# Reordering of independent work on the Pool, Scalar, Vector and Tensor engines: query-projection prologue, last attention batch, value projection and MLP weight splits

A Trainium2 kernel in raw Bass, reviewed for correctness before it was run.

## The reference

~~~python
import numpy as np
import jax
import jax.numpy as jnp
def _softmax(x, axis=-1):
    return jax.nn.softmax(x, axis=axis)
def _gelu(x):
    return jax.nn.gelu(x, approximate=True)
def _silu(x):
    return jax.nn.silu(x)
def _sigmoid(x):
    return jax.nn.sigmoid(x)
def _layernorm(x, axis=-1, eps=1e-05):
    m = jnp.mean(x, axis=axis, keepdims=True)
    v = jnp.var(x, axis=axis, keepdims=True)
    return (x - m) / jnp.sqrt(v + eps)
def _scatter_add(tgt, idx, src, axis=0):
    return tgt.at[idx].add(src)
def _segment_sum(src, seg, n):
    return jax.ops.segment_sum(src, seg, n)
kernel_name = 'mk_xattn_ffn_d1_seqx_r4_db1f3e'
def setup_inputs(seed: int=0):
    np.random.seed(seed)
    _w = jnp.asarray
    def _rec_inputs():
        import jax
        import jax.numpy as jnp
        _rk = jax.random.key(seed)
        x = -0.000125 + 0.9999 * jax.random.normal(jax.random.fold_in(_rk, 1), (32, 112, 512), jnp.float32)
        _lenS = 112 - jax.random.randint(jax.random.fold_in(_rk, 7), (32,), 0, max(1, 112 // 4) + 1, jnp.int32)
        _lenS2 = 375 - jax.random.randint(jax.random.fold_in(_rk, 8), (32,), 0, max(1, 375 // 4) + 1, jnp.int32)
        _ctx_2048P = jax.random.normal(jax.random.fold_in(_rk, 11), (32, 16, 512), jnp.float32)
        _ctx_2048c = jax.random.dirichlet(jax.random.fold_in(_rk, 511), 0.3 * jnp.ones((16,), jnp.float32), (32, 375))
        _ctx_2048t = jnp.einsum('bsk,bkd->bsd', _ctx_2048c, _ctx_2048P)
        _ctx_2048t = _ctx_2048t * jax.lax.rsqrt(jnp.mean(jnp.square(_ctx_2048t)) + 1e-12) * 0.953939
        ctx_2048 = 1.72703e-05 + 1.00003 * (_ctx_2048t + 0.3 * jax.random.normal(jax.random.fold_in(_rk, 611), (32, 375, 512), jnp.float32))
        return (x, ctx_2048)
    x, ctx_2048 = _rec_inputs()
    def _L0_xattn_setup():
        import jax, jax.numpy as jnp
        import numpy as np
        DIM = 512
        NH = 16
        HD = DIM // NH
        EPS = 1e-06
        IMG_LEN = 257
        def rms_norm(x, w, eps=EPS):
            xf = x.astype(jnp.float32)
            y = xf * jax.lax.rsqrt(jnp.mean(xf * xf, axis=-1, keepdims=True) + eps)
            return y.astype(x.dtype) * w
        def linear(x, w, b):
            return jnp.einsum('blc,oc->blo', x, w) + b
        def attention(q, k, v):
            scale = 1.0 / jnp.sqrt(jnp.asarray(HD, q.dtype))
            scores = jnp.einsum('bqhd,bkhd->bhqk', q, k) * scale
            probs = jax.nn.softmax(scores, axis=-1)
            return jnp.einsum('bhqk,bkhd->bqhd', probs, v)
        key = jax.random.key(seed)
        ks = jax.random.split(key, 12)
        B, L = (2, 2048)
        s = 0.02
        inp = {'x': jax.random.normal(ks[0], (B, L, DIM), jnp.float32), 'context': jax.random.normal(ks[1], (B, 769, DIM), jnp.float32), 'q_w': jax.random.normal(ks[2], (DIM, DIM), jnp.float32) * s, 'q_b': jnp.zeros((DIM,), jnp.float32), 'k_w': jax.random.normal(ks[3], (DIM, DIM), jnp.float32) * s, 'k_b': jnp.zeros((DIM,), jnp.float32), 'v_w': jax.random.normal(ks[4], (DIM, DIM), jnp.float32) * s, 'v_b': jnp.zeros((DIM,), jnp.float32), 'k_img_w': jax.random.normal(ks[5], (DIM, DIM), jnp.float32) * s, 'k_img_b': jnp.zeros((DIM,), jnp.float32), 'v_img_w': jax.random.normal(ks[6], (DIM, DIM), jnp.float32) * s, 'v_img_b': jnp.zeros((DIM,), jnp.float32), 'o_w': jax.random.normal(ks[7], (DIM, DIM), jnp.float32) * s, 'o_b': jnp.zeros((DIM,), jnp.float32), 'norm_q_w': jnp.ones((DIM,), jnp.float32), 'norm_k_w': jnp.ones((DIM,), jnp.float32), 'norm_k_img_w': jnp.ones((DIM,), jnp.float32)}
        return inp
    _L0_xattn_all = _L0_xattn_setup()
    _L0_xattn_in = {k: v for k, v in _L0_xattn_all.items() if k in ('q_w', 'q_b', 'k_w', 'k_b', 'v_w', 'v_b', 'k_img_w', 'k_img_b', 'v_img_w', 'v_img_b', 'o_w', 'o_b', 'norm_q_w', 'norm_k_w', 'norm_k_img_w')}
    del _L0_xattn_all
    def _L0_ffn_setup():
        import jax, jax.numpy as jnp
        import numpy as np
        CAPACITY = 0.125
        HEAD_DIM = 128
        N_HEADS = 16
        N_KV_HEADS = 8
        ROPE_THETA = 10000.0
        EPS = 1e-06
        def _rms_norm(x, w):
            return x * jax.lax.rsqrt(jnp.mean(x * x, axis=-1, keepdims=True) + EPS) * w
        def _rotate_half(t):
            h = t.shape[-1] // 2
            return jnp.concatenate([-t[..., h:], t[..., :h]], axis=-1)
        key = jax.random.key(seed)
        ks = jax.random.split(key, 12)
        B, T, D = (4, 1024, 512)
        I = 2048
        s = 0.02
        return {'hidden_states': jax.random.normal(ks[0], (B, T, D), jnp.float32), 'w_router': jax.random.normal(ks[1], (D,), jnp.float32) * s, 'wq': jax.random.normal(ks[2], (D, N_HEADS * HEAD_DIM), jnp.float32) * s, 'bq': jnp.zeros((N_HEADS * HEAD_DIM,), jnp.float32), 'wk': jax.random.normal(ks[3], (D, N_KV_HEADS * HEAD_DIM), jnp.float32) * s, 'bk': jnp.zeros((N_KV_HEADS * HEAD_DIM,), jnp.float32), 'wv': jax.random.normal(ks[4], (D, N_KV_HEADS * HEAD_DIM), jnp.float32) * s, 'bv': jnp.zeros((N_KV_HEADS * HEAD_DIM,), jnp.float32), 'wo': jax.random.normal(ks[5], (N_HEADS * HEAD_DIM, D), jnp.float32) * s, 'w_gate': jax.random.normal(ks[6], (D, I), jnp.float32) * s, 'w_up': jax.random.normal(ks[7], (D, I), jnp.float32) * s, 'w_down': jax.random.normal(ks[8], (I, D), jnp.float32) * s, 'ln1_w': jnp.ones((D,), jnp.float32), 'ln2_w': jnp.ones((D,), jnp.float32)}
    _L0_ffn_all = _L0_ffn_setup()
    _L0_ffn_in = {k: v for k, v in _L0_ffn_all.items() if k in ('w_router', 'wq', 'bq', 'wk', 'bk', 'wv', 'bv', 'wo', 'w_gate', 'w_up', 'w_down', 'ln1_w', 'ln2_w')}
    del _L0_ffn_all
    return {'x': x, 'ctx_2048': ctx_2048, 'L0_xattn_q_w': _L0_xattn_in['q_w'], 'L0_xattn_q_b': _L0_xattn_in['q_b'], 'L0_xattn_k_w': _L0_xattn_in['k_w'], 'L0_xattn_k_b': _L0_xattn_in['k_b'], 'L0_xattn_v_w': _L0_xattn_in['v_w'], 'L0_xattn_v_b': _L0_xattn_in['v_b'], 'L0_xattn_k_img_w': _L0_xattn_in['k_img_w'], 'L0_xattn_k_img_b': _L0_xattn_in['k_img_b'], 'L0_xattn_v_img_w': _L0_xattn_in['v_img_w'], 'L0_xattn_v_img_b': _L0_xattn_in['v_img_b'], 'L0_xattn_o_w': _L0_xattn_in['o_w'], 'L0_xattn_o_b': _L0_xattn_in['o_b'], 'L0_xattn_norm_q_w': _L0_xattn_in['norm_q_w'], 'L0_xattn_norm_k_w': _L0_xattn_in['norm_k_w'], 'L0_xattn_norm_k_img_w': _L0_xattn_in['norm_k_img_w'], 'L0_ffn_w_router': _L0_ffn_in['w_router'], 'L0_ffn_wq': _L0_ffn_in['wq'], 'L0_ffn_bq': _L0_ffn_in['bq'], 'L0_ffn_wk': _L0_ffn_in['wk'], 'L0_ffn_bk': _L0_ffn_in['bk'], 'L0_ffn_wv': _L0_ffn_in['wv'], 'L0_ffn_bv': _L0_ffn_in['bv'], 'L0_ffn_wo': _L0_ffn_in['wo'], 'L0_ffn_w_gate': _L0_ffn_in['w_gate'], 'L0_ffn_w_up': _L0_ffn_in['w_up'], 'L0_ffn_w_down': _L0_ffn_in['w_down'], 'L0_ffn_ln1_w': _L0_ffn_in['ln1_w'], 'L0_ffn_ln2_w': _L0_ffn_in['ln2_w']}
def reference(x, ctx_2048, L0_xattn_q_w, L0_xattn_q_b, L0_xattn_k_w, L0_xattn_k_b, L0_xattn_v_w, L0_xattn_v_b, L0_xattn_k_img_w, L0_xattn_k_img_b, L0_xattn_v_img_w, L0_xattn_v_img_b, L0_xattn_o_w, L0_xattn_o_b, L0_xattn_norm_q_w, L0_xattn_norm_k_w, L0_xattn_norm_k_img_w, L0_ffn_w_router, L0_ffn_wq, L0_ffn_bq, L0_ffn_wk, L0_ffn_bk, L0_ffn_wv, L0_ffn_bv, L0_ffn_wo, L0_ffn_w_gate, L0_ffn_w_up, L0_ffn_w_down, L0_ffn_ln1_w, L0_ffn_ln2_w):
    import jax
    import jax.numpy as jnp
    def _L0_xattn_ref(x, context, q_w, q_b, k_w, k_b, v_w, v_b, k_img_w, k_img_b, v_img_w, v_img_b, o_w, o_b, norm_q_w, norm_k_w, norm_k_img_w):
        import jax, jax.numpy as jnp
        import numpy as np
        DIM = 512
        NH = 16
        HD = DIM // NH
        EPS = 1e-06
        IMG_LEN = 257
        def rms_norm(x, w, eps=EPS):
            xf = x.astype(jnp.float32)
            y = xf * jax.lax.rsqrt(jnp.mean(xf * xf, axis=-1, keepdims=True) + eps)
            return y.astype(x.dtype) * w
        def linear(x, w, b):
            return jnp.einsum('blc,oc->blo', x, w) + b
        def attention(q, k, v):
            scale = 1.0 / jnp.sqrt(jnp.asarray(HD, q.dtype))
            scores = jnp.einsum('bqhd,bkhd->bhqk', q, k) * scale
            probs = jax.nn.softmax(scores, axis=-1)
            return jnp.einsum('bhqk,bkhd->bqhd', probs, v)
        B, L, _ = x.shape
        ctx_img = context[:, :IMG_LEN]
        ctx_txt = context[:, IMG_LEN:]
        q = rms_norm(linear(x, q_w, q_b), norm_q_w).reshape(B, L, NH, HD)
        k = rms_norm(linear(ctx_txt, k_w, k_b), norm_k_w).reshape(B, -1, NH, HD)
        v = linear(ctx_txt, v_w, v_b).reshape(B, -1, NH, HD)
        k_img = rms_norm(linear(ctx_img, k_img_w, k_img_b), norm_k_img_w).reshape(B, -1, NH, HD)
        v_img = linear(ctx_img, v_img_w, v_img_b).reshape(B, -1, NH, HD)
        img_x = attention(q, k_img, v_img)
        txt_x = attention(q, k, v)
        out = (txt_x + img_x).reshape(B, L, DIM)
        return linear(out, o_w, o_b)
    def _L0_ffn_ref(hidden_states, w_router, wq, bq, wk, bk, wv, bv, wo, w_gate, w_up, w_down, ln1_w, ln2_w):
        import jax, jax.numpy as jnp
        import numpy as np
        CAPACITY = 0.125
        HEAD_DIM = 128
        N_HEADS = 16
        N_KV_HEADS = 8
        ROPE_THETA = 10000.0
        EPS = 1e-06
        def _rms_norm(x, w):
            return x * jax.lax.rsqrt(jnp.mean(x * x, axis=-1, keepdims=True) + EPS) * w
        def _rotate_half(t):
            h = t.shape[-1] // 2
            return jnp.concatenate([-t[..., h:], t[..., :h]], axis=-1)
        B, T, D = hidden_states.shape
        k = max(1, int(T * CAPACITY))
        scores = jnp.einsum('btd,d->bt', hidden_states, w_router)
        _, idx = jax.lax.top_k(scores, k)
        idx = jnp.sort(idx, axis=-1)
        b = jnp.arange(B)[:, None]
        sel = hidden_states[b, idx]
        sel_scores = scores[b, idx]
        S = B * k
        x = sel.reshape(S, D)
        pos = idx.reshape(S)
        inv_freq = 1.0 / ROPE_THETA ** (jnp.arange(0, HEAD_DIM, 2, dtype=jnp.float32) / HEAD_DIM)
        ang = pos.astype(jnp.float32)[:, None] * inv_freq
        cos = jnp.concatenate([jnp.cos(ang), jnp.cos(ang)], axis=-1)[:, None, :]
        sin = jnp.concatenate([jnp.sin(ang), jnp.sin(ang)], axis=-1)[:, None, :]
        h = _rms_norm(x, ln1_w)
        q = (h @ wq + bq).reshape(S, N_HEADS, HEAD_DIM)
        kk = (h @ wk + bk).reshape(S, N_KV_HEADS, HEAD_DIM)
        v = (h @ wv + bv).reshape(S, N_KV_HEADS, HEAD_DIM)
        q = q * cos + _rotate_half(q) * sin
        kk = kk * cos + _rotate_half(kk) * sin
        rep = N_HEADS // N_KV_HEADS
        kk = jnp.repeat(kk, rep, axis=1)
        v = jnp.repeat(v, rep, axis=1)
        att = jnp.einsum('shd,thd->hst', q, kk) / np.sqrt(HEAD_DIM)
        causal = jnp.tril(jnp.ones((S, S), bool))
        att = jnp.where(causal[None], att, jnp.finfo(att.dtype).min)
        att = jax.nn.softmax(att, axis=-1)
        attn_out = jnp.einsum('hst,thd->shd', att, v).reshape(S, N_HEADS * HEAD_DIM) @ wo
        x1 = x + attn_out
        h2 = _rms_norm(x1, ln2_w)
        mlp = jax.nn.silu(h2 @ w_gate) * (h2 @ w_up) @ w_down
        processed = x1 + mlp
        gate = jax.nn.sigmoid(sel_scores).reshape(S, 1)
        gated = gate * processed + (1.0 - gate) * x
        output = hidden_states.at[b, idx].set(gated.reshape(B, k, D))
        return output
    x = x + _L0_xattn_ref(_layernorm(x, axis=-1), ctx_2048, L0_xattn_q_w, L0_xattn_q_b, L0_xattn_k_w, L0_xattn_k_b, L0_xattn_v_w, L0_xattn_v_b, L0_xattn_k_img_w, L0_xattn_k_img_b, L0_xattn_v_img_w, L0_xattn_v_img_b, L0_xattn_o_w, L0_xattn_o_b, L0_xattn_norm_q_w, L0_xattn_norm_k_w, L0_xattn_norm_k_img_w)
    x = x + _L0_ffn_ref(_layernorm(x, axis=-1), L0_ffn_w_router, L0_ffn_wq, L0_ffn_bq, L0_ffn_wk, L0_ffn_bk, L0_ffn_wv, L0_ffn_bv, L0_ffn_wo, L0_ffn_w_gate, L0_ffn_w_up, L0_ffn_w_down, L0_ffn_ln1_w, L0_ffn_ln2_w)
    return x
_drawn_inputs = setup_inputs
def setup_inputs(seed=0):
    import zlib
    import numpy as np
    out = dict(_drawn_inputs(seed))
    spreads = {'L0_xattn_q_b': (0.0, 0.617),
     'L0_xattn_k_b': (0.0, 0.8),
     'L0_xattn_v_b': (0.0, 0.1),
     'L0_xattn_k_img_b': (0.0, 0.8),
     'L0_xattn_v_img_b': (0.0, 0.1),
     'L0_xattn_o_b': (0.0, 0.1),
     'L0_xattn_norm_q_w': (1.0, 0.6),
     'L0_xattn_norm_k_w': (1.0, 0.6),
     'L0_xattn_norm_k_img_w': (1.0, 0.6),
     'L0_ffn_bq': (0.0, 0.8),
     'L0_ffn_bk': (0.0, 0.8),
     'L0_ffn_bv': (0.0, 0.675),
     'L0_ffn_ln1_w': (1.0, 0.6),
     'L0_ffn_ln2_w': (1.0, 0.6)}
    factors = {'L0_ffn_w_router': 2.905,
     'L0_ffn_wq': 8.0,
     'L0_ffn_wk': 8.0,
     'L0_ffn_wv': 4.977,
     'L0_ffn_wo': 3.75,
     'L0_ffn_w_gate': 4.47,
     'L0_ffn_w_up': 4.384,
     'L0_ffn_w_down': 4.396}
    for name, (base, spread) in spreads.items():
        noise = np.random.default_rng([zlib.crc32(name.encode()), seed]).standard_normal(out[name].shape)
        drawn = base * np.exp(spread * noise) if base else spread * noise
        out[name] = jnp.asarray(drawn.astype(out[name].dtype))
    for name, factor in factors.items():
        out[name] = (out[name] * factor).astype(out[name].dtype)
    return out
~~~

## The kernel before

This version passed the check below.

Parts that the change does not touch are left out, as marked.

~~~python
from contextlib import ExitStack
import concourse.bass as bass
from concourse import mybir
ACT = mybir.ActivationFunctionType
ALU = mybir.AluOpType
AX = mybir.AxisListType
F32 = mybir.dt.float32
F32R = mybir.dt.float32r
BF16 = mybir.dt.bfloat16
B, L, D = 32, 112, 512
IMG, CTX = 257, 375
TXT = CTX - IMG
NH, HD = 16, 32
P = 128
KC = D // P
GH = P // HD
NG = NH // GH
IMG_MAIN = IMG - 1
TAIL = TXT
NKEY = CTX + 1
CHUNK_C = TXT + 1
CTXC = TXT + IMG_MAIN
TOK_ROWS = (L, TXT, P, P)
KEY_AT = (None, 0, TAIL + 1, TAIL + 1 + P)
LN_EPS, RMS_EPS = 1e-5, 1e-6
SCALE = HD ** -0.5
NT = B * L // P
CTX_PARTS = (slice(0, TXT), slice(TXT, CTXC))
CHUNKS = [(0, CHUNK_C), (CHUNK_C, P), (CHUNK_C + P, P)]
TOPK = max(1, int(L * 0.125))
S = B * TOPK
NC = S // L
BPC = B // NC
FH, FKV, FD = 16, 8, 128
FF = 2048
FC = FF // P
FSCALE = FD ** -0.5
HALF = FD // 2
LAG = 3
WARM = 16
MASKED = -1e30
FAR = 1000.0
EARLY = NC - 1
EARLY_B = EARLY * BPC
RANK_BANK = (None, 6, 0)
HEADS = [*range(FH, FH + FKV), *range(FH)]
NHEAD = FH + FKV
AMONG = LAG + 1
VALUE_TILES = [(half, c) for half in range(2) for c in range(EARLY)] + [(half, EARLY) for half in range(2)]
def build(nc, t, out):
    with ExitStack() as ctx:
        def sb(name, shape, dt=F32):
            return ctx.enter_context(nc.sbuf_tensor(name, shape, dt))
        def sem(name):
            return ctx.enter_context(nc.semaphore(name))
        ps = ctx.enter_context(nc.psum_tensor("ps", [P, 8, 512], F32))
        bank0, bank1 = ps[:, 0, :], ps[:, 1, :]
        vtail_dram = nc.dram_tensor("vtail_dram", (B, D), F32, kind="Internal").ap()
        q_dram = nc.dram_tensor("q_dram", (P, KC, B * L), F32, kind="Internal").ap()
        xh_dram = nc.dram_tensor("xh_dram", (B * L, 2 * D), F32, kind="Internal").ap()
# ... lines 61 to 80 left out
        def p1(name, shape, dt=F32):
            return phase1.enter_context(nc.sbuf_tensor(name, shape, dt))
        W = ["q", "k", "k_img", "v_img", "v", "o"]
# ... lines 84 to 102 left out
        cos_tab, sin_tab = (under_qT.enter_context(nc.sbuf_tensor(n, [L, P], F32)) for n in ("cos_tab", "sin_tab"))
        normed_last = under_qT.enter_context(nc.sbuf_tensor("normed_last", [L, D], F32))
# ... lines 105 to 112 left out
        def qp(name, shape, dt=F32):
            return q_phase.enter_context(nc.sbuf_tensor(name, shape, dt))
# ... lines 115 to 165 left out
        ring = [raw_weights.enter_context(nc.sbuf_tensor(f"ring{j}", [P, 4 * FF], F32)) for j in range(3)]
        raw_weights.close()
        over_v_img = ExitStack()
        over_v_img.enter_context(nc.sbuf_tensor("ring_front", [P, 6 * FF], F32))
        x_last = over_v_img.enter_context(nc.sbuf_tensor("x_last", [L, D], F32))
# ... lines 171 to 183 left out
        wo_hi = over_bv.enter_context(nc.sbuf_tensor("wo_hi", [P, 2, D], F32R))
# ... lines 185 to 189 left out
        over_hT = under_hT.enter_context(nc.sbuf_tensor("over_hT", [P, KC, S], F32))
# ... lines 191 to 193 left out
        hT_lo = over_normed.enter_context(nc.sbuf_tensor("hT_lo", [P, KC, S], F32R))
# ... lines 195 to 197 left out
        gate_junk = under_cos.enter_context(nc.sbuf_tensor("gate_junk", [L, D], F32))
# ... lines 199 to 202 left out
        qT = qk.enter_context(nc.sbuf_tensor("qT", [P, FH, S], F32))
        kT = qk.enter_context(nc.sbuf_tensor("kT", [P, FKV, S], F32))
        qk.close()
        over_q = ExitStack()
        attn_hi = over_q.enter_context(nc.sbuf_tensor("attn_hi", [P, FH, S], F32R))
        over_q.close()
        mlp = ExitStack()
        m_prod = mlp.enter_context(nc.sbuf_tensor("m_prod", [P, 2, S], F32))
        m_hi = mlp.enter_context(nc.sbuf_tensor("m_hi", [P, 3, S], F32R))
        m_lo = mlp.enter_context(nc.sbuf_tensor("m_lo", [P, 3, S], F32R))
        down_hi = mlp.enter_context(nc.sbuf_tensor("down_hi", [P, 4, D], F32R))
        rstd_row = mlp.enter_context(nc.sbuf_tensor("rstd_row", [P, S], F32))
        root_row = mlp.enter_context(nc.sbuf_tensor("root_row", [P, S], F32))
        mlp.enter_context(nc.sbuf_tensor("mlp_gap", [P, FH * S - 10 * S - 4 * D], F32))
        gate_up_hi = mlp.enter_context(nc.sbuf_tensor("gate_up_hi", [P, 3, 2, KC, P], F32R))
# ... lines 218 to 220 left out
        mid_raw = over_vals.enter_context(nc.sbuf_tensor("mid_raw", [P, KC, S], F32))
        mid_sq = over_vals.enter_context(nc.sbuf_tensor("mid_sq", [P, KC, S], F32))
# ... lines 223 to 233 left out
        attn_lo = over_cos_k.enter_context(nc.sbuf_tensor("attn_lo", [P, 2, S], F32R))
        over_cos_k.close()
        rotated = over_cos_k.enter_context(nc.sbuf_tensor("rotated", [P, 2, S], F32))
# ... lines 237 to 255 left out
        q_bias_loaded, q_loaded = sem("q_bias_loaded"), sem("q_loaded")
        b0_full, b0_done, b1_full, b1_done = sem("b0_full"), sem("b0_done"), sem("b1_full"), sem("b1_done")
        mean_full, xT_lo_done = sem("mean_full"), sem("xT_lo_done")
        sq_done, rms_inv = sem("sq_done"), sem("rms_inv")
# ... lines 260 to 300 left out
        def key_slot(n, k):
            if k == 2:
                return b1_full, b1_done, bank1, 3 * n - 1 if not isinstance(n, int) or n else 0
            return b0_full, b0_done, bank0, 4 * n + k // 2
        def value_slot(n, k):
            if k == 1:
                return b1_full, b1_done, bank1, 3 * n if not isinstance(n, int) or n else 1
            return b0_full, b0_done, bank0, 4 * n + 2 + k // 2
        def o_slot(i):
            return 3 * i + 4 if not isinstance(i, int) or i < B - 1 else 3 * B - 1
# ... lines 311 to 318 left out
        PIECES = 2 * len(W)
        PIECE_AT = {5 * j // 2: j + 2 for j in range(PIECES - 2)}
# ... lines 321 to 327 left out
        def _(sp):
# ... lines 329 to 354 left out
            def pre():
# ... lines 356 to 370 left out
                for k in range(NT + 2):
                    if k + 4 < NT:
                        sp.wait_ge(xT_lo_done, k + 1)
                        sp.wait_ge(ln1_step, 2 * k + 1)
                        load_x(k + 4)
                    if k in PIECE_AT:
                        sp.wait_ge(piece_hi, 2 * PIECE_AT[k] - 2)
                        sp.wait_ge(piece_lo, PIECE_AT[k] - 1)
                        load_piece(PIECE_AT[k])
                    if k == 9:
                        load_rows(((nq_row, "norm_q_w"), (w_txt[:], "norm_k_w"), (w_img[:], "norm_k_img_w")), norms_loaded)
# ... lines 382 to 454 left out
        def _(pool):
# ... lines 456 to 493 left out
            def pre():
                nc.gpsimd.memset(ident[:], 0.0)
                nc.gpsimd.memset(later[:], 1.0).then_inc(consts_zeroed, 1)
                pool.wait_ge(consts_zeroed, 1)
                nc.gpsimd.affine_select(out=ident[:], in_=ident[:], compare_op=ALU.not_equal, fill=1.0, base=0,
                                        pattern=[[-1, P]], channel_multiplier=1)
                nc.gpsimd.affine_select(out=later[:], in_=later[:], compare_op=ALU.is_ge, fill=0.0, base=-1,
                                        pattern=[[1, L]], channel_multiplier=-1)
                nc.gpsimd.memset(top[0][:], 0.0)
# ... lines 503 to 515 left out
                for k in range(NT + 1):
# ... lines 517 to 527 left out
                    if k == 25:
# ... lines 529 to 531 left out
                        pool.wait_ge(consts2, 1)
                        nc.gpsimd.affine_select(out=causal[:], in_=causal[:], compare_op=ALU.is_ge, fill=MASKED, base=0,
                                                pattern=[[-1, L]], channel_multiplier=1)
                        nc.gpsimd.affine_select(out=ident_bf[:], in_=ident_bf[:], compare_op=ALU.not_equal, fill=1.0, base=0,
                                                pattern=[[-1, L]], channel_multiplier=1).then_inc(consts2, 1)
                for k in range(1, 4):
# ... lines 538 to 599 left out
                w, lo, hi = head_weights(h)
                nc.gpsimd.tensor_tensor(lo, w, hi.bitcast(F32), ALU.subtract).then_inc(w_lo_done, 1)
            normalise_h(B - 1)
            output(B - 1)
            weights_lo(0)
            pool.wait_ge(tok_ready, 2)
            pool.wait_ge(xh_stored, 16 * B)
            gather(EARLY)
            weights_lo(1)
            token_roots(slice(EARLY, NC), 2)
            pool.wait_ge(normed_ready, NC)
            weights_lo(2)
            weights_lo(3)
            def rotate(t_):
                pool.wait_ge(head_read, t_ + 1)
                h = HEADS[t_]
                dst = qT[:, h, :] if h < FH else kT[:, h - FH, :]
                nc.gpsimd.tensor_tensor(dst, dst, rotated_half(t_), ALU.add).then_inc(head_ready, 1)
            for t_ in range(NHEAD):
                if t_ + 4 < NHEAD:
                    weights_lo(t_ + 4)
                rotate(t_)
            for h in range(FH):
                pool.wait_ge(w_hi_done, FH + FKV + 2 + h + 1)
                nc.gpsimd.tensor_tensor(wo_lo[:, h, :], wo[:, h, :], wo_hi[:, h % 2].bitcast(F32), ALU.subtract).then_inc(w_lo_done, 1)
            def half_rest(j, e):
                pool.wait_ge(gate_up_hi_done, 2 * j + e + 1)
                w, lo = ((w_gate, w_gate_lo), (w_up, w_up_lo))[e]
                cols = slice(j * P, (j + 1) * P)
                nc.gpsimd.tensor_tensor(lo[:, :, cols], w[:, :, cols], gate_up_hi[:, j % 3, e].bitcast(F32), ALU.subtract).then_inc(gate_up_lo_done, 1)
            def gate_up_rest(j):
                half_rest(j, 0)
                half_rest(j, 1)
            gate_up_rest(0)
            gate_up_rest(1)
            half_rest(2, 0)
            pool.wait_ge(sums_ready, NC + 1)
            nc.gpsimd.tensor_tensor(rstd[:], sums[:], neg_half[0:L].to_broadcast([L, NC]), ALU.pow).then_inc(rstd_ready, 1)
            pool.wait_ge(rstd_ready, 3)
            nc.gpsimd.tensor_tensor(sums[:], sums[:], pos_half[0:L].to_broadcast([L, NC]), ALU.pow).then_inc(root_ready, 1)
            half_rest(2, 1)
            pool.wait_ge(silu_step, 1)
            for j in range(FC):
                if 0 < j < FC - 2:
                    gate_up_rest(j + 2)
                pool.wait_ge(down_hi_done, j + 1)
                nc.gpsimd.tensor_tensor(w_down_lo[:, j, :], w_down[:, j, :], down_hi[:, j % 4].bitcast(F32), ALU.subtract).then_inc(down_lo_done, 1)
                if 3 <= j < 3 + KC:
                    pool.wait_ge(row_ready, 2)
                    pool.wait_ge(mid_squared, KC)
                    nc.gpsimd.tensor_tensor(mid_raw[:, j - 3, :], mid_raw[:, j - 3, :], root_row[:], ALU.mult).then_inc(mid_scaled, 1)
            for c in range(NC):
                pool.wait_ge(final_ready, c + 1)
                nc.gpsimd.indirect_dma_start(out.rearrange("b l d -> (b l) d"), bass.IndirectOffsetOnAxis(ap=tok[:, c:c + 1], axis=0),
                                             keep[:, c], None).then_inc(scattered, 16)
            pool.wait_ge(scattered, 16 * NC)
        @block.scalar
        def _(act):
            def split_ctx(n, part):
                cols = CTX_PARTS[part]
                if part == 0:
                    act.wait_ge(ctx_loaded, 16 * n + 16)
                nc.scalar.activation(ctx_hi[:, :, cols], ctx_raw[:, :, cols], ACT.Copy).then_inc(ctx_hi_done, 1)
            def x_hi(t_):
                act.wait_ge(x_loaded[t_ % 4], 32 * (t_ // 4) + 32 if t_ else 16)
                if t_ >= 2:
                    act.wait_ge(qp_full, t_ - 1)
                nc.scalar.activation(xT_hi[t_ % 2][:], xc[t_ % 4], ACT.Copy).then_inc(xT_hi_done, 1)
            def q_squares(t_):
                act.wait_ge(qp_done, t_ + 1)
                if t_:
                    act.wait_ge(q_sq_done, t_)
                nc.scalar.activation(sq_junk[:], q_row[t_ % 2][:], ACT.Square, scale=D ** -0.5, accum_out=tile_sq[:, t_:t_ + 1]).then_inc(q_sq_done, 1)
            def q_scale(t_):
                act.wait_ge(q_inv, t_ + 1)
                nc.scalar.activation(q_row[t_ % 2][:, 0:D], q_row[t_ % 2][:, 0:D], ACT.Copy, scale=tile_inv[:, t_:t_ + 1]).then_inc(q_scaled, 1)
# ... lines 676 to 710 left out
                nc.scalar.activation(prob[:, g % 2, 1:3, :].rearrange("p c (j q) -> p j c q", j=GH),
                                     ps[:, 2:6, L:3 * L].rearrange("p j (c q) -> p j c q", c=2), ACT.Exp).then_inc(exp_done, 1)
            def value_image(n, k):
                full, done, bank, slot = value_slot(n, k)
                dst = (v_a, v_b)[k]
                act.wait_ge(full, slot + 1)
                if not isinstance(n, int) or n:
                    act.wait_ge(pv_full, 4 * n)
                nc.scalar.activation(dst[:], bank, ACT.Copy).then_inc(done, 1)
            def value_text(i):
                act.wait_ge(b0_full, 4 * i + 4)
                nc.scalar.activation(v_txt[0:TXT], bank0[0:TXT], ACT.Copy).then_inc(b0_done, 1)
            def o_hi(i):
                act.wait_ge(pv_done, 4 * i + 4)
                nc.scalar.activation(oT_hi[:], oT, ACT.Copy).then_inc(oT_hi_done, 1)
            def pre():
                def query_piece(c):
                    act.wait_ge(centred, c + 1)
                    nc.scalar.activation(w_hi["q"][:, c, :], stage[:, c // 2, D * (c % 2):D * (c % 2) + D], ACT.Copy).then_inc(piece_hi, 1)
                def piece(j):
                    act.wait_ge(piece_loaded[j % 2], 16 * (j // 2) + 16)
                    nc.scalar.activation(w_hi[W[j // 2]][:, 2 * (j % 2):2 * (j % 2) + 2, :],
                                         stage[:, j % 2, :].rearrange("p (c o) -> p c o", c=2), ACT.Copy).then_inc(piece_hi, 2)
                by_segment = pick_rows[:].rearrange("p (g s) -> p g s", s=2)
                x_hi(0)
                for c in range(KC):
                    query_piece(c)
                act.wait_ge(consts_ready, 1)
                for k in range(NT + 1):
                    if k + 1 < NT:
                        x_hi(k + 1)
                    if k:
                        q_squares(k - 1)
                    if k >= 2:
                        q_copy(k - 2)
                    if k:
                        q_scale(k - 1)
                    if k - 3 in PIECE_AT:
                        piece(PIECE_AT[k - 3])
                    if k == 12:
                        act.wait_ge(pick_loaded, 16)
                        nc.scalar.activation(pick_c[:, :, 0:TXT], by_segment[:, :, 0:1].to_broadcast([P, NG, TXT]), ACT.Copy)
                        nc.scalar.activation(pick_c[:, :, TXT:CHUNK_C], by_segment[:, :, 1:2], ACT.Copy)
                    if k == 14:
                        nc.scalar.activation(pick_img[:], by_segment[:, :, 1:2].to_broadcast([P, NG, P]), ACT.Copy).then_inc(pick_ready, 1)
                    if k == 18:
                        act.wait_ge(tails_loaded, 16)
                        nc.scalar.activation(k_tail_hi[:], ctx_tail, ACT.Copy).then_inc(tail_split, 1)
                    if k in (22, 24):
                        split_ctx(0, k // 2 - 11)
                squares(0, 1)
                q_copy(NT - 1)
                squares(0, 2)
                squares(0, 3)
                act.wait_ge(pro_done, 1)
                act.wait_ge(sq_done, 3)
                nc.scalar.activation(sq_junk[0:B, 0:D], tail_proj, ACT.Square, scale=D ** -0.5, accum_out=sq_sum[0:B, 4:5]).then_inc(tail_step, 1)
                act.wait_ge(consts_ready, 3)
                split_kq(0)
                value_image(0, 0)
            def body(i, n, m, p):
                value_image(i, 1)
                if p is not None:
                    o_hi(p)
                else:
                    act.wait_ge(consts_ready, 3)
                value_text(i)
                split_ctx(n, 0)
                split_ctx(n, 1)
                turn_top(i, 0)
                squares(n, 1)
                turn_top(i, 1)
                exps(i, 0)
                squares(n, 2)
# ... lines 785 to 789 left out
                value_image(n, 0)
            def o_hi_part(i, g):
                act.wait_ge(pv_done, 4 * i + g + 1)
                nc.scalar.activation(oT_hi[:, g], oT[:, g], ACT.Copy).then_inc(oT_hi_done, 1)
            def value_weights_hi(half):
                act.wait_ge(ring_loaded[0], 16)
                cols = slice(512 * half, 512 * half + 512)
                nc.scalar.activation(wv_hi[:, :, cols], wv[:, :, cols], ACT.Copy).then_inc(w_hi_done, 1)
            def token_squares(c):
                act.wait_ge(gathered[c], 16)
                if c:
                    act.wait_ge(sums_ready, c)
                nc.scalar.activation(tok_junk[:], xh_sel[:, c, 1], ACT.Square, accum_out=sums[:, c:c + 1]).then_inc(sums_ready, 1)
            def token_normed(c):
                nc.scalar.activation(normed[:, c], xh_sel[:, c, 1], ACT.Copy, scale=rstd[:, c:c + 1]).then_inc(normed_ready, 1)
            def hT_early(kc):
                act.wait_ge(hT_full, kc + 1)
                at = FH + FKV + kc
                nc.scalar.activation(hT_hi[:, kc, 0:EARLY * L], ps[:, 2 + kc, 0:EARLY * L], ACT.Copy, scale=fvec[:, at:at + 1]).then_inc(hT_hi_done, 1)
            def last(i, p):
                value_image(i, 1)
                o_hi(p)
                value_weights_hi(0)
                value_weights_hi(1)
                token_squares(0)
                turn_top(i, 0)
                turn_top(i, 1)
                token_squares(1)
                exps(i, 0)
                value_text(i)
                token_squares(2)
                exps(i, 1)
                exps(i, 2)
                o_hi_part(i, 0)
                act.wait_ge(rstd_ready, 1)
                token_normed(0)
                exps(i, 3)
                o_hi_part(i, 1)
                token_normed(1)
                token_normed(2)
                act.wait_ge(fvec_loaded, 16)
                hT_early(0)
                o_hi_part(i, 2)
                for kc in range(1, KC):
                    hT_early(kc)
                o_hi_part(i, 3)
            over_batches(act, pre, body, last)
            def weights_hi(t_):
                act.wait_ge(*((ring_loaded[1], 16) if t_ < FKV else (ring_loaded[0], 32)))
                if t_ == 0:
                    act.wait_ge(b1_full, o_slot(B - 1) + 1)
                if t_ >= 4:
                    act.wait_ge(head_full, t_ - 3)
                w, _, hi = head_weights(t_)
                nc.scalar.activation(hi, w, ACT.Copy).then_inc(w_hi_done, 1)
            for h in range(4):
                weights_hi(h)
            act.wait_ge(rope_full, 2)
            for k, table in enumerate((cos, sin)):
                nc.scalar.activation(table[:], ps[:, 6 + k, 0:S], ACT.Copy).then_inc(rope_ready, 1)
            for k, table in enumerate((cos_k, sin_k)):
                nc.scalar.activation(table[:], ps[:, 6 + k, 0:S], ACT.Copy, scale=FSCALE).then_inc(rope_ready, 1)
            for kc in range(KC):
                at = FH + FKV + kc
                act.wait_ge(hT_full, KC + 2 * (kc // 2) + 2)
                nc.scalar.activation(hT_hi[:, kc, EARLY * L:S], ps[:, kc // 2, L * (kc % 2):L * (kc % 2 + 1)], ACT.Copy,
                                     scale=fvec[:, at:at + 1]).then_inc(hT_hi_done, 1)
            for h in range(4, FH + FKV):
                weights_hi(h)
            act.wait_ge(val_ready, 2 * NC)
            act.wait_ge(ring_loaded[2], 16)
            def turn_evac(k):
                c = k % NC
                act.wait_ge(pT_full, k + 1)
                h = k // NC
                if c == 0 and h >= 2:
                    act.wait_ge(attn_full, h - 1)
                nc.scalar.activation(probT[h % 2][:, 0:c + 1, c * L:(c + 1) * L],
                                     ps[0:L, 6, 0:(c + 1) * L].rearrange("t (b q) -> t b q", b=c + 1), ACT.Copy).then_inc(pT_ready, 1)
            def attn_rounded(h):
                act.wait_ge(attn_full, h + 1)
# ... lines 871 to 941 left out
        def _(dve):
# ... lines 943 to 979 left out
            def add_tail(i, g):
                dve.wait_ge(img_summed, 4 * i + g + 1)
                last_rows = slice(P - HD, CHUNK_C)
                nc.vector.scalar_tensor_tensor(prob_img[last_rows, g % 2], prob[last_rows, g % 2, 0, :], ones_last[last_rows, 0:1],
                                               prob_img[last_rows, g % 2], ALU.mult, ALU.add).then_inc(tail_added, 1)
            def normalise(i, g):
                dve.wait_ge(pv_full, 4 * i + g + 1)
                bank = ps[:, 6 + g % 2, 0:4 * L].rearrange("p (k q) -> p k q", k=4)
# ... lines 988 to 1001 left out
            def ln2(p):
# ... lines 1003 to 1006 left out
                nc.vector.bn_aggr(ln2_mv[:], ln2_stats[:]).then_inc(ln2_step, 1)
            def ranks(q):
                dve.wait_ge(score_turned, q + 1)
                score_row = ps[0:L, 7, 2 * L:3 * L]
# ... lines 1011 to 1019 left out
            def pre():
                def piece(j):
                    dve.wait_ge(piece_hi, 2 * j + 2)
                    c2 = slice(2 * (j % 2), 2 * (j % 2) + 2)
# ... lines 1024 to 1030 left out
                for c in range(KC):
                    centre(c)
                piece(0)
                piece(1)
                x_rest(1)
                ln1(0)
# ... lines 1037 to 1041 left out
                for k in range(1, NT):
                    if 1 < k < NT - 1:
                        x_rest(k + 1)
                    if k + 2 < NT:
                        ln1(k + 2)
                    if k - 4 in PIECE_AT:
                        piece(PIECE_AT[k - 4])
                    if k == 14:
                        dve.wait_ge(norms_loaded, 16 * 3)
# ... lines 1051 to 1097 left out
            def body(i, n, m, p):
# ... lines 1099 to 1124 left out
                add_bias(n, 3)
                scale_k(n, 2)
                if p is not None:
                    ranks(p)
                normalise(i, 0)
                add_tail(i, 1)
                scale_k(n, 3)
                normalise(i, 1)
                add_tail(i, 2)
                add_tail(i, 3)
                normalise(i, 2)
                tail_keys(n)
                normalise(i, 3)
            def o_rest_part(i, g):
                dve.wait_ge(oT_hi_done, i + g + 1)
                nc.vector.tensor_tensor(oT_lo[:, g], oT[:, g], oT_hi[:, g].bitcast(F32), ALU.subtract).then_inc(oT_lo_done, 1)
            def hT_rest(kc):
                at = FH + FKV + kc
                dve.wait_ge(hT_hi_done, kc + 1)
                nc.vector.scalar_tensor_tensor(hT_lo[:, kc, 0:EARLY * L], ps[:, 2 + kc, 0:EARLY * L], fvec[:, at:at + 1],
                                               hT_hi[:, kc, 0:EARLY * L].bitcast(F32), ALU.mult, ALU.subtract).then_inc(hT_ready, 1)
            def last(i, p):
                group_max(i, 0)
                o_rest(p)
                group_max(i, 1)
                group_max(i, 2)
                add_residual(p)
                group_max(i, 3)
                ln2(p)
                score(p)
                normalise(i, 0)
                normalise(i, 1)
                o_rest_part(i, 0)
                o_rest_part(i, 1)
                normalise(i, 2)
                o_rest_part(i, 2)
                normalise(i, 3)
                o_rest_part(i, 3)
                ranks(p)
                dve.wait_ge(fvec_loaded, 16)
                hT_rest(0)
                hT_rest(1)
            over_batches(dve, pre, body, last)
            dve.wait_ge(b1_full, o_slot(B - 1) + 1)
            dve.wait_ge(xres_ready, B)
            dve.wait_ge(xh_stored, 16 * (B - 1))
            dve.wait_ge(out_ready, B - 1)
            nc.vector.tensor_tensor(xh[:, 0], bank1[0:L], x_last[:], ALU.add).then_inc(b1_done, 1)
            ln2(B - 1)
            hT_rest(2)
            hT_rest(3)
            def add_value_bias(m):
                half, c = VALUE_TILES[m]
                cols = slice(512 * half, 512 * half + 512)
                dve.wait_ge(val_full, m + 1)
                nc.vector.tensor_tensor(vals[:, c, cols], ps[0:L, 2 + m % 4, :], bv_row[:, cols], ALU.add).then_inc(val_ready, 1)
            dve.wait_ge(fvec_loaded, 32)
            score(B - 1)
            add_value_bias(0)
            ranks(B - 1)
            choose(slice(EARLY_B, B), 2)
            place(slice(EARLY_B, B), 2)
            tokens(slice(EARLY, NC), 2)
            add_value_bias(1)
            add_value_bias(2)
            dve.wait_ge(gathered[EARLY], 16)
            nc.vector.scalar_tensor_tensor(normed_last[:], xh_sel[:, EARLY, 1], 1.0, xh_sel[:, EARLY, 1], ALU.mult, ALU.mult,
                                           accum_out=sums[:, EARLY:NC]).then_inc(sums_ready, 1)
            add_value_bias(3)
            dve.wait_ge(rstd_ready, 2)
            nc.vector.tensor_scalar(normed_last[:], xh_sel[:, EARLY, 1], rstd[:, EARLY:NC], None, ALU.mult).then_inc(normed_ready, 1)
            add_value_bias(4)
            for kc in range(KC):
                at = FH + FKV + kc
                dve.wait_ge(hT_hi_done, KC + 2 * (kc // 2) + 2)
                nc.vector.scalar_tensor_tensor(hT_lo[:, kc, EARLY * L:S], ps[:, kc // 2, L * (kc % 2):L * (kc % 2 + 1)], fvec[:, at:at + 1],
                                               hT_hi[:, kc, EARLY * L:S].bitcast(F32), ALU.mult, ALU.subtract).then_inc(hT_ready, 1)
            for m in range(5, 2 * NC):
                add_value_bias(m)
            dve.wait_ge(rope_ready, 4)
            dve.wait_ge(out_stored, 16 * B + 16)
            def rope(t_, parts=range(3)):
                if 0 in parts:
                    dve.wait_ge(head_full, t_ + 1)
                    if t_ >= 4:
                        dve.wait_ge(head_ready, t_ - 3 if t_ < NHEAD - AMONG else t_ - 1)
                h = HEADS[t_]
                head, bias = ps[:, t_ % 2, 0:S], fvec[:, h:h + 1]
                dst = qT[:, h, :] if h < FH else kT[:, h - FH, :]
                c_, s_ = (cos, sin) if h < FH else (cos_k, sin_k)
                r = rotated_half(t_)
                if 0 in parts:
                    nc.vector.scalar_tensor_tensor(r[0:HALF], head[HALF:P], bias[HALF:P], s_[HALF:P], ALU.add, ALU.mult)
                if 1 in parts:
                    nc.vector.scalar_tensor_tensor(r[HALF:P], head[0:HALF], bias[0:HALF], s_[0:HALF], ALU.add, ALU.mult)
                if 2 in parts:
                    nc.vector.scalar_tensor_tensor(dst, head, bias, c_[:], ALU.add, ALU.mult).then_inc(head_read, 1)
            for t_ in range(NHEAD - AMONG):
                rope(t_)
            def scale_probs(k):
                c = k % NC
                dve.wait_ge(prob_ready, k + 1)
                nc.vector.reciprocal(prob_sum[:, c:c + 1], prob_sum[:, c:c + 1]).then_inc(inv_ready, 1)
                dve.wait_ge(inv_ready, k + 1)
                part = prob2[:, k % (LAG + 1), 0:(c + 1) * L]
                nc.vector.tensor_scalar(part, part, prob_sum[:, c:c + 1], None, ALU.mult).then_inc(prob_scaled, 1)
            for k in range(FH * NC + LAG + 3):
# ... lines 1232 to 1320 left out
        def _(pe):
# ... lines 1322 to 1432 left out
            def weighted_values(i, g, n):
                pe.wait_ge(exp_done, 8 * i + 2 * g + 2)
                if g == 0:
                    pe.wait_ge(vtail_loaded, 16 * i + 16)
                    pe.wait_ge(b0_done, 4 * i + 4)
                    pe.wait_ge(b1_done, value_slot(i, 1)[3] + 1)
                if g >= 2:
# ... lines 1440 to 1537 left out
            def output_part(i, g):
# ... lines 1539 to 1542 left out
                if g == KC - 1:
                    made.then_inc(b1_full, 1)
            def fill(bank, turns):
                for _ in range(turns):
                    nc.tensor.transpose(ps[:, bank, 0:P], ident[:], ident[:])
            def last(i, p):
                scores(i, 0)
                values(i, 2, range(0, 2))
                scores(i, 1)
                output(p, range(0, 2))
                scores(i, 2)
                pe.wait_ge(pv_done, 4 * i)
                turn_top(i, 0)
                output(p, range(2, 4))
                scores(i, 3)
                values(i, 2, range(2, 4))
                turn_top(i, 1)
                scores_T(i, 0)
                pe.wait_ge(b1_done, o_slot(p) + 1)
                fill(1, 10)
                scores_T(i, 1)
                weighted_values(i, 0, None)
                scores_T(i, 2)
                weighted_values(i, 1, None)
                scores_T(i, 3)
                weighted_values(i, 2, None)
                weighted_values(i, 3, None)
                output_part(i, 0)
                output_part(i, 1)
                pe.wait_ge(normed_ready, EARLY)
                for kc in range(KC):
                    for c in range(EARLY):
                        made = nc.tensor.transpose(ps[:, 2 + kc, c * L:(c + 1) * L], normed[:, c, kc * P:(kc + 1) * P], ident[0:L, 0:L])
                    made.then_inc(hT_full, 1)
                output_part(i, 2)
                pe.wait_ge(b0_done, 4 * i + 4)
                fill(0, 6)
                pe.wait_ge(pv_done, 4 * i + 4)
                turn_score(p)
                output_part(i, 3)
            over_batches(pe, pre, body, last)
            def value_tile(m, chunks=range(KC)):
                half, c = VALUE_TILES[m]
                if 0 in chunks:
                    pe.wait_ge(w_lo_done, half + 1)
                    if m >= 4:
                        pe.wait_ge(val_ready, m - 3)
                cols, w_cols = slice(c * L, (c + 1) * L), slice(512 * half, 512 * half + 512)
                for kc in chunks:
                    if m in (0, 2 * EARLY):
                        pe.wait_ge(hT_ready, KC * (m > 0) + kc + 1)
                    made = mm3(ps[0:L, 2 + m % 4, :], hT_hi[:, kc, cols], hT_lo[:, kc, cols], wv_hi[:, kc, w_cols], wv_lo[:, kc, w_cols],
                               kc == 0, kc == KC - 1)
                if KC - 1 in chunks:
                    made.then_inc(val_full, 1)
            first, second = range(0, 2), range(2, 4)
            value_tile(0)
            value_tile(1, first)
            turn_score(B - 1)
            value_tile(1, second)
            count_before(slice(EARLY_B, B), 2)
            value_tile(2, range(0, 1))
            find_tokens(range(EARLY, NC), 2)
            value_tile(2, range(1, KC))
            pe.wait_ge(rope_loaded, 32)
            pe.wait_ge(rank_done, B)
            for k, table in enumerate((cos_tab, sin_tab)):
                nc.tensor.matmul(ps[:, 6 + k, 0:S], table[:], hot, start=True, stop=True).then_inc(rope_full, 1)
            value_tile(3)
            value_tile(4, first)
            pe.wait_ge(normed_ready, NC)
            for kc in range(KC):
                made = nc.tensor.transpose(ps[:, kc // 2, L * (kc % 2):L * (kc % 2 + 1)], normed_last[:, kc * P:(kc + 1) * P], ident[0:L, 0:L])
                if kc % 2:
                    made.then_inc(hT_full, 2)
            value_tile(4, second)
            value_tile(5, first)
            value_tile(5, second)
            value_tile(6)
            value_tile(7)
            def project_head(t_):
                pe.wait_ge(w_lo_done, t_ + 3)
                if t_ >= 2:
                    pe.wait_ge(head_read, t_ - 1)
                _, lo, hi = head_weights(t_)
                for kc in range(KC):
                    made = mm3(ps[:, t_ % 2, 0:S], hi[:, kc, :], lo[:, kc, :], hT_hi[:, kc, :], hT_lo[:, kc, :], kc == 0, kc == KC - 1)
                made.then_inc(head_full, 1)
            for t_ in range(NHEAD - AMONG):
                project_head(t_)
            pe.wait_ge(val_ready, 2 * NC)
            def att(k):
                h, c = k // NC, k % NC
                if c == 0:
                    pe.wait_ge(head_ready, FKV + h + 1)
                if k >= 2:
                    pe.wait_ge(prob_ready, k - 1)
                o_ = ps[0:L, 4 + k % 2, 0:(c + 1) * L]
                nc.tensor.matmul(o_, qT[:, h, c * L:(c + 1) * L], kT[:, h // 2, 0:(c + 1) * L], start=True, stop=False)
                nc.tensor.matmul(o_[:, c * L:(c + 1) * L], ident_bf[:], causal[:], start=False, stop=True).then_inc(att_full, 1)
            def turn_probs(k):
                c = k % NC
                pe.wait_ge(prob_scaled, k + 1)
                if k:
                    pe.wait_ge(pT_ready, k)
                for b in range(c + 1):
                    last = nc.tensor.transpose(ps[0:L, 6, b * L:(b + 1) * L], prob2[:, k % (LAG + 1), b * L:(b + 1) * L], ident[0:L, 0:L])
                last.then_inc(pT_full, 1)
            def weigh(h):
                pe.wait_ge(pT_ready, NC * h + NC)
                if h:
                    pe.wait_ge(attn_ready, h)
# ... lines 1655 to 1675 left out
            for k in range(FH * NC):
# ... lines 1677 to 1685 left out
                elif k == FH * NC - 2:
                    output_T(FH - 3, first)
            weigh(FH - 2)
            turn_probs(FH * NC - 3)
# ... lines 1690 to 1692 left out
            turn_probs(FH * NC - 1)
            output_T(FH - 2, first)
            weigh(FH - 1)
            output_T(FH - 2, second)
            output_T(FH - 1)
            def down(j):
# ... lines 1699 to 1753 left out
def kernel(**inputs):
# ... lines 1755 to 1793 left out
    for k, v in arrays.items():
        feeds[f"in_{k}_dram"] = v
        t[k] = nc.dram_tensor(f"in_{k}_dram", v.shape, mybir.dt.from_np(v.dtype), kind="ExternalInput").ap()
    out = nc.dram_tensor("out_dram", (B, L, D), F32, kind="ExternalOutput").ap()
# ... lines 1798 to 1801 left out
~~~

## The change

The change rebalances the in-order instruction streams so that engines wait less around the hand-over from cross-attention to the token-selection FFN. On Scalar and Vector the last batch's output splits and normalisations run earlier, and the ranking of batch B-2 moves out of the last batch into the tail. On the Tensor engine the value tiles are redistributed around the score turn, the counting and the token search, and the bank 0 filler transposes are removed. In the prologue, weight pieces are rounded before the query scaling, and on Pool the third gate/up remainder follows the two power operations. No arithmetic is meant to change.

~~~diff
--- before.py
+++ after.py
@@ -631,14 +631,13 @@
                 half_rest(j, 0)
                 half_rest(j, 1)
             gate_up_rest(0)
             gate_up_rest(1)
-            half_rest(2, 0)
             pool.wait_ge(sums_ready, NC + 1)
             nc.gpsimd.tensor_tensor(rstd[:], sums[:], neg_half[0:L].to_broadcast([L, NC]), ALU.pow).then_inc(rstd_ready, 1)
             pool.wait_ge(rstd_ready, 3)
             nc.gpsimd.tensor_tensor(sums[:], sums[:], pos_half[0:L].to_broadcast([L, NC]), ALU.pow).then_inc(root_ready, 1)
-            half_rest(2, 1)
+            gate_up_rest(2)
             pool.wait_ge(silu_step, 1)
             for j in range(FC):
                 if 0 < j < FC - 2:
                     gate_up_rest(j + 2)
@@ -742,12 +741,12 @@
                     if k:
                         q_squares(k - 1)
                     if k >= 2:
                         q_copy(k - 2)
+                    if k - 3 in PIECE_AT:
+                        piece(PIECE_AT[k - 3])
                     if k:
                         q_scale(k - 1)
-                    if k - 3 in PIECE_AT:
-                        piece(PIECE_AT[k - 3])
                     if k == 12:
                         act.wait_ge(pick_loaded, 16)
                         nc.scalar.activation(pick_c[:, :, 0:TXT], by_segment[:, :, 0:1].to_broadcast([P, NG, TXT]), ACT.Copy)
                         nc.scalar.activation(pick_c[:, :, TXT:CHUNK_C], by_segment[:, :, 1:2], ACT.Copy)
@@ -827,13 +826,13 @@
                 o_hi_part(i, 1)
                 token_normed(1)
                 token_normed(2)
                 act.wait_ge(fvec_loaded, 16)
+                o_hi_part(i, 2)
                 hT_early(0)
-                o_hi_part(i, 2)
+                o_hi_part(i, 3)
                 for kc in range(1, KC):
                     hT_early(kc)
-                o_hi_part(i, 3)
             over_batches(act, pre, body, last)
             def weights_hi(t_):
                 act.wait_ge(*((ring_loaded[1], 16) if t_ < FKV else (ring_loaded[0], 32)))
                 if t_ == 0:
@@ -1156,12 +1155,11 @@
                 normalise(i, 1)
                 o_rest_part(i, 0)
                 o_rest_part(i, 1)
                 normalise(i, 2)
+                normalise(i, 3)
                 o_rest_part(i, 2)
-                normalise(i, 3)
                 o_rest_part(i, 3)
-                ranks(p)
                 dve.wait_ge(fvec_loaded, 16)
                 hT_rest(0)
                 hT_rest(1)
             over_batches(dve, pre, body, last)
@@ -1172,8 +1170,9 @@
             nc.vector.tensor_tensor(xh[:, 0], bank1[0:L], x_last[:], ALU.add).then_inc(b1_done, 1)
             ln2(B - 1)
             hT_rest(2)
             hT_rest(3)
+            ranks(B - 2)
             def add_value_bias(m):
                 half, c = VALUE_TILES[m]
                 cols = slice(512 * half, 512 * half + 512)
                 dve.wait_ge(val_full, m + 1)
@@ -1189,11 +1188,11 @@
             add_value_bias(2)
             dve.wait_ge(gathered[EARLY], 16)
             nc.vector.scalar_tensor_tensor(normed_last[:], xh_sel[:, EARLY, 1], 1.0, xh_sel[:, EARLY, 1], ALU.mult, ALU.mult,
                                            accum_out=sums[:, EARLY:NC]).then_inc(sums_ready, 1)
-            add_value_bias(3)
             dve.wait_ge(rstd_ready, 2)
             nc.vector.tensor_scalar(normed_last[:], xh_sel[:, EARLY, 1], rstd[:, EARLY:NC], None, ALU.mult).then_inc(normed_ready, 1)
+            add_value_bias(3)
             add_value_bias(4)
             for kc in range(KC):
                 at = FH + FKV + kc
                 dve.wait_ge(hT_hi_done, KC + 2 * (kc // 2) + 2)
@@ -1574,10 +1573,8 @@
                     for c in range(EARLY):
                         made = nc.tensor.transpose(ps[:, 2 + kc, c * L:(c + 1) * L], normed[:, c, kc * P:(kc + 1) * P], ident[0:L, 0:L])
                     made.then_inc(hT_full, 1)
                 output_part(i, 2)
-                pe.wait_ge(b0_done, 4 * i + 4)
-                fill(0, 6)
                 pe.wait_ge(pv_done, 4 * i + 4)
                 turn_score(p)
                 output_part(i, 3)
             over_batches(pe, pre, body, last)
@@ -1596,28 +1593,28 @@
                 if KC - 1 in chunks:
                     made.then_inc(val_full, 1)
             first, second = range(0, 2), range(2, 4)
             value_tile(0)
-            value_tile(1, first)
+            value_tile(1)
+            value_tile(2, range(0, 1))
             turn_score(B - 1)
-            value_tile(1, second)
+            value_tile(2, range(1, 3))
             count_before(slice(EARLY_B, B), 2)
-            value_tile(2, range(0, 1))
+            value_tile(2, range(3, KC))
+            value_tile(3, range(0, 1))
             find_tokens(range(EARLY, NC), 2)
-            value_tile(2, range(1, KC))
+            value_tile(3, range(1, KC))
             pe.wait_ge(rope_loaded, 32)
             pe.wait_ge(rank_done, B)
             for k, table in enumerate((cos_tab, sin_tab)):
                 nc.tensor.matmul(ps[:, 6 + k, 0:S], table[:], hot, start=True, stop=True).then_inc(rope_full, 1)
-            value_tile(3)
-            value_tile(4, first)
+            value_tile(4)
+            value_tile(5, first)
             pe.wait_ge(normed_ready, NC)
             for kc in range(KC):
                 made = nc.tensor.transpose(ps[:, kc // 2, L * (kc % 2):L * (kc % 2 + 1)], normed_last[:, kc * P:(kc + 1) * P], ident[0:L, 0:L])
                 if kc % 2:
                     made.then_inc(hT_full, 2)
-            value_tile(4, second)
-            value_tile(5, first)
             value_tile(5, second)
             value_tile(6)
             value_tile(7)
             def project_head(t_):
~~~

## The check

The check is the build for the chip, then a run in the instruction-level simulator with its race detector on. The run must end, and the outputs must be finite and agree with the reference within bounds. The ways it can end:

A. it passes
B. a data race: two accesses to the same memory (SBUF, PSUM or DRAM) that nothing orders, a PSUM bank conflict among them
C. a semaphore race: a wait that different increments can meet, or an increment or clear that is not ordered with a wait and can change what the wait sees
D. deadlock or hang: instructions wait on each other for ever, whether the build finds the cycle, the simulator stops, or the run times out
E. NaN or inf turns up in an output or on the way
F. wrong values: finite, but they differ from the reference by more than the check allows
G. a read of memory that was never written or still holds another tile's data, or an access out of bounds
H. the build refuses the kernel: no space, an operand or instruction that the hardware rules do not allow, or a check of the builder such as low-precision accumulation
I. the chip stops the program with an error

## The review, before the run

The arithmetic is unchanged. The risk lies in ordering that the old sequence gave for free. B=32, i=31, p=30, NC=4, EARLY=3, KC=4.

**hT_lo against normed (least trusted).** `hT_lo` comes from a stack called `over_normed`. The file's other names (`attn_hi` in `over_q`, `mid_raw` in `over_vals`, `wo_hi` in `over_bv`) mean memory reused after that tensor dies. A tensor `over_hT` of exactly `[P, KC, S]` stands just before; the stack's name would put `normed` under `hT_lo`. The separate `normed_last` fits this too. The declaration of `normed` itself is hidden.

PE reads `normed[:, c, kc*P:(kc+1)*P]` in twelve transposes and increments `hT_full` after each kc. DVE `hT_rest(0)` writes `hT_lo[:, 0, 0:336]`. With equal bases those are words 0..335 of `normed`, which are columns 0..335 of c=0. The kc=1 and kc=2 transposes read columns 128..383.

Before the change, two chains put every transpose ahead of `hT_rest(0)`:
- `ranks(p)` waited for `score_turned`, and PE issues `turn_score(p)` after all the transposes.
- `o_rest_part(i, 3)` waited for `oT_hi_done` 35, which ACT gave only after `hT_early(3)`, hence `hT_full` 4.

Both are gone. `ranks` has left `last`, and `o_hi_part(i, 3)` now follows only `hT_early(0)`. `hT_rest(0)` is left with `hT_hi_done` 1, which implies `hT_full` 1 and kc=0 only. `fvec_loaded` is a load and says nothing about these transposes on PE. If the overlay is as named, PE reads and DVE writes are unordered. `hT_rest(1)` has the same problem with `hT_full` 2: it writes words 448..783, and kc=2 and kc=3 reads fall there. `hT_rest(2)` and `(3)` are safe behind `b1_full` of the last output.

**ranks(B-2) and bank 7.** It still runs before `score(B-1)`. Between `turn_score(30)` and that point PE writes only bank 1 and banks 2 to 4. The rope tables wait for `rank_done` 32. No cycle: `turn_score(30)` precedes `output_part(31, 3)`, whose `b1_full` DVE awaits first.

**Last batch, deadlock.** `normalise(i, 3)` needs `weighted_values(i, 3)`, which PE issues before any output part. `o_hi_part(i, 2)` and `(i, 3)` need only `pv_done`. PE output parts 2 and 3 then get their low halves. No cycle.

**Removed bank 0 wait and fill.** `weighted_values(i, 0)` already has `pe.wait_ge(b0_done, 4 * i + 4)`, so later bank 0 writes stay ordered. The fill result appears to have no reader.

**Value tiles.** Tile 0 waits for all four early `hT_ready` counts, freeing banks 2 to 5. Tiles 4, 5, 6, 7 need `val_ready` 1, 2, 3, 4. Biases 0 to 2 precede the `normed_last` work, and bias 3 follows it and needs only tile 3. Tile 5's first half needs bias 1, before the `normed_ready` wait. Of the value tiles, only 6 and 7 need the late `hT_lo`. The split accumulation groups in banks 3, 4 and 5 stay alone there. The Trainium skill's "PSUM — Partial Sum Buffer" makes another group's opening matmul in the same bank and quadrant the danger, and the visible intervening writes use other banks.

**normed_last.** Its two DVE writes are ordered through `sums_ready`, Pool and `rstd_ready` 2. Moving bias 3 does not matter.

**Prologue.** `piece` needs the SP load of trip k-3, which depends on earlier pieces and x tiles, not on `q_scale(k-1)`. `piece_hi` counts keep their order.

**Pool.** Gate/up counts 5 and 6 are still both given. A hang needs the producer of `sums_ready` NC+1 to sit behind count 5 on PE. That code is hidden but this is unlikely.

No shape, dtype or numeric formula changes.

Chances: A 0.30, B 0.58, C 0.02, D 0.05, E 0.01, F 0.02, G 0.01, H 0.005, I 0.005.

Forecast: B

## The result

The version failed with a data race.

~~~text
RaceCondition: Single-core race (core 0)
WRITE(hT_lo) without proper synchronization with prior op READ(normed) which is PE instruction #9850, but this WRITE is only synchronized with PE instructions through #9849.
Prior Instruction I-6591 :  PE Matmult out=[dt.float32@ps_set+1536:[[4096, 128], [1, 112]]] in=[dt.float32@ident_set:[[128, 112], [1, 112]], dt.float32@normed_set+128:[[2048, 112], [1, 128]]] start_tensor_calc=True stop_tensor_calc=True is_transpose=True tile_size=(128, 128) tile_position=(0, 0) 
Current Instruction I-3295 : DVE TensorScalarPtr wait:S[hT_hi_done]>=1 out=[dt.float32r@hT_lo_set:[[1792, 128], [1, 336]]] in=[dt.float32@ps_set+1024:[[4096, 128], [1, 336]], dt.float32@fvec_set+24:[[32, 128], [1, 1]], dt.float32@hT_hi_set:[[1792, 128], [1, 336]]] op0=AluOpType.mult reverse0=False op1=AluOpType.subtract reverse1=False apply_transpose=False is_tensor_scalar_addr=False is_scalar_tensor_tensor=True is_tensor_tensor_scan=False negate_second_output=False  update:S[hT_ready]++1
~~~

## The repair

A later version passed the same check. Against the failing version:

~~~diff
--- before.py
+++ after.py
@@ -1154,36 +1154,38 @@
                 normalise(i, 0)
                 normalise(i, 1)
                 o_rest_part(i, 0)
                 o_rest_part(i, 1)
                 normalise(i, 2)
                 normalise(i, 3)
                 o_rest_part(i, 2)
                 o_rest_part(i, 3)
                 dve.wait_ge(fvec_loaded, 16)
+                dve.wait_ge(hT_full, KC)
                 hT_rest(0)
                 hT_rest(1)
             over_batches(dve, pre, body, last)
             dve.wait_ge(b1_full, o_slot(B - 1) + 1)
             dve.wait_ge(xres_ready, B)
             dve.wait_ge(xh_stored, 16 * (B - 1))
             dve.wait_ge(out_ready, B - 1)
             nc.vector.tensor_tensor(xh[:, 0], bank1[0:L], x_last[:], ALU.add).then_inc(b1_done, 1)
             ln2(B - 1)
             hT_rest(2)
             hT_rest(3)
             ranks(B - 2)
             def add_value_bias(m):
                 half, c = VALUE_TILES[m]
                 cols = slice(512 * half, 512 * half + 512)
                 dve.wait_ge(val_full, m + 1)
                 nc.vector.tensor_tensor(vals[:, c, cols], ps[0:L, 2 + m % 4, :], bv_row[:, cols], ALU.add).then_inc(val_ready, 1)
             dve.wait_ge(fvec_loaded, 32)
+            dve.wait_ge(rank_done, B - 1)
             score(B - 1)
             add_value_bias(0)
             ranks(B - 1)
             choose(slice(EARLY_B, B), 2)
             place(slice(EARLY_B, B), 2)
             tokens(slice(EARLY, NC), 2)
             add_value_bias(1)
             add_value_bias(2)
             dve.wait_ge(gathered[EARLY], 16)
~~~

## Which parts matter

Each of these was run through the same check:

- only the part of the repair at lines 1163 to 1163 (from `hT_rest(0)`) of the failing version: failed with a data race ("RaceCondition: Single-core race (core 0) / WRITE(score_now) without proper synchronization with prior op READ(score_now) which is DVE instruction #1390, but this WRITE is only synchronized with DVE instructions through #1389. / Prior Instruction I-3316 : DVE TensorScalarPtr wait:S[rank_step]>=31 out=[dt.float32@equal_set:[[112, 112], [1, 112]], dt.float32@rank_set+30:[[32, 112], [1, 1]]] in=[dt.float32@ps_set+3808:[[4096, 112], [1, 112]], dt.float32@score_now_set:[[1, 112], [1, 1]], dt.float32@equal_set:[[112, 112], [1, 112]]] op0=AluOpType.is_ge reverse")
- only the part of the repair at lines 1181 to 1181 (from `score(B - 1)`) of the failing version: failed with a data race, as before

## Why

The tool names two accesses that share memory under different names. The write is DVE `hT_rest(0)`: its PSUM operand `ps_set+1024` is bank 2, and `fvec_set+24` is `FH + FKV + 0`. The read is PE #9850. Its output `ps_set+1536` is bank 3, column 0, and its input `normed_set+128` is c=0, columns 128..255. That is the first transpose of kc=1.

PE issues three transposes for each kc and puts `made.then_inc(hT_full, 1)` on the last of them. ACT `hT_early(0)` waits for `hT_full` 1 and then increments `hT_hi_done`. `hT_rest(0)` waits for `hT_hi_done` 1. The chain therefore reaches the last transpose of kc=0, the instruction just before #9850, and this is the tool's "only synchronized with PE instructions through #9849". The nine transposes of kc=1 to 3 may still be reading `normed` while DVE writes 336 words per partition of `hT_lo`.

The old code had two chains that covered them:
- `ranks(p)` stood before `hT_rest(0)` and waits for `score_turned`; PE runs `turn_score(p)` after all the transposes.
- `o_rest_part(i, 3)` waits for `oT_hi_done` 35; ACT gave it only after `hT_early(3)`, which waits for `hT_full` 4.

The change moved `ranks` out of `last` and put `o_hi_part(i, 3)` ahead of `hT_early(1)`. It removed both chains.

`dve.wait_ge(hT_full, KC)` cures this. `hT_full` 4 means that the last transpose of kc=3 is done, so both `hT_rest(0)` and `hT_rest(1)` are safe. It adds no cycle: DVE reaches it after `o_rest_part(i, 3)`, the last thing the remaining output parts take from DVE in visible code.

With that line alone the check still fails, on a second race that the first had hidden. The prior read writes `rank_set+30` and takes its scores from `ps_set+3808`, which is bank 7, column 224. It is part of `ranks(30)`, that is `ranks(B - 2)`. The printed message stops before it shows the later write to `score_now`. The wait that cures this run stands on DVE just before `score(B - 1)`, so the write is most likely one in that call, on the same engine. After the move, the only wait between the two calls is `dve.wait_ge(fvec_loaded, 32)`, which is the semaphore of a load and does not cover `ranks(B - 2)`. On that reading, the checker does not take program order on DVE as enough for this write after a read. In the old code many instructions and waits stood between the two calls; which of them gave the order cannot be told from the lines printed.

`dve.wait_ge(rank_done, B - 1)` makes DVE wait for its own ranking of batch 30. One increment per batch fits the visible `pe.wait_ge(rank_done, B)`. With this line alone the check fails as before. Both lines are therefore needed, and each removes its own race by a real ordering.

The reorderings in the prologue, on Pool, in the value tiles and around the bank 0 fill are kept in the passing version and have no part in either message.

The evidence does not give the base addresses of `normed` and `hT_lo`. The message shows only that they overlap. Whether keeping just one of the two old chains would have sufficed for the first race was not run.

## On a chip

The first race can do harm on a chip: the Trainium skill's "Trainium Architecture — The Big Picture" calls unsynchronised concurrent access by independent engines a real hazard, and a DVE write that lands early would give the later transposes wrong tokens without an error. Whether the timing would let DVE win is not shown. For the second race, the skill's "VectorE: DVE Perf Modes" measures stale same-engine reads after writes but not a write after a read, so whether the chip or only the checker objects is open.

## The review in hindsight

The review was right on the letter and on the first race. The deciding step was to ask what else `hT_lo` might cover, from the name `over_normed`, and then to count what `hT_hi_done` 1 implies: "`hT_full` 1 and kc=0 only". It named both lost chains, and the tool's #9849/#9850 boundary is the kc=0/kc=1 boundary it predicted.

It missed the second race. Under "ranks(B-2) and bank 7" it wrote "It still runs before `score(B-1)`" and took code order on one engine as enough. The `score_now` buffer appears only in lines left out, so it could not be named. The visible code still gave a reason to ask: this kernel waits on DVE's own increments elsewhere, as in `dve.wait_ge(inv_ready, k + 1)` straight after the `reciprocal` that gives it. The move left only `dve.wait_ge(fvec_loaded, 32)` between the two calls.

## What to carry to other kernels

When a reordering moves an instruction that waits, list every later access that leaned on that wait, including accesses to other tensors laid over the same memory. For a tensor placed over a dead one, count whether the writer's wait covers the last read of the old tensor, not only the first piece of the new data. When two calls on one engine are brought close together, look for a wait on that engine's own increment between the read and the rewrite of a shared scratch buffer. A race detector may report one race and hide the next, so check the whole move and not just the pair it names.
